# A change to a kernel

A Trainium2 kernel in raw Bass. Each change is traced through the code before it is run; then its result is given, and at the end why.

## The inputs

The reference program's inputs, by name, type and shape:

~~~text
x: float32 [1, 2048, 256]
ctx_1024: float32 [1, 1601, 256]
_lenS2: int32 [1]
L0_xattn_ln_g: float32 [256]
L0_xattn_ln_b: float32 [256]
L0_xattn_Wq: float32 [256, 1024]
L0_xattn_bq: float32 [1024]
L0_xattn_Wk: float32 [256, 1024]
L0_xattn_bk: float32 [1024]
L0_xattn_Wv: float32 [256, 1024]
L0_xattn_bv: float32 [1024]
L0_xattn_Wo: float32 [1024, 256]
L0_xattn_bo: float32 [256]
L0_ffn_gate_w: float32 [8, 256]
L0_ffn_w1: float32 [8, 512, 256]
L0_ffn_w2: float32 [8, 256, 512]
L0_ffn_w3: float32 [8, 512, 256]
~~~

## The kernel

This version passes the check below. Parts that the changes do not touch are left out, as marked.

~~~python
from contextlib import ExitStack
import concourse.bass as bass
from concourse import mybir
P = 128
F32 = mybir.dt.float32
BF16 = mybir.dt.bfloat16
I32 = mybir.dt.int32
U32 = mybir.dt.uint32
ALU = mybir.AluOpType
ACT = mybir.ActivationFunctionType
AX_X = mybir.AxisListType.X
S, D, H, HD = 2048, 256, 16, 64
L = 1601
E, FF = 8, 512
EPS = 1e-5
DT = D // P
KT = -(-L // P)
LP = KT * P
ST = S // P
PAIRS = H // 2
QC = 512
CH = S // QC
QT = QC // P
VW = 2 * HD + 1
BLOCKS = 2 * CH
LAG = 2
PRING = 4
QK_UNITS = 8
FT = FF // P
WC = 2 * DT * FF + FT * D
MT = (2 * S + E * (P - 1)) // P
KEY_TILES = (10, 11, 12, 13)
RW = 2 * D + 2
CLEAR_ROWS = -(-MT // (PAIRS - 1)) * P
CLEAR_STEP = (MT * P - CLEAR_ROWS) // (PAIRS - 2)
class Plan:
    def __init__(self, kt):
        self.kt = kt
        self.gsize = [2] * (kt // 2) + [1] * (kt % 2)
        self.groups = len(self.gsize)
        self.pool_groups = (1, self.groups // 2 + 1)
        self.dve_groups = tuple(m for m in range(self.groups) if m not in self.pool_groups)
        self.kc = kt * P // 4
        self.v_units = -(-kt // 4)
# ... lines 45 to 52 stand in the diff
            self.part_slots = 1
        self.block_parts = QT * len(self.parts)
        order = [m % self.groups for m in range(-2, self.groups - 2)]
        each = [self.block_parts // self.groups] * self.groups
        for j in sorted(range(self.groups), key=lambda j: order[j] not in self.pool_groups)[:self.block_parts % self.groups]:
            each[j] += 1
        self.parts_at = [list(range(sum(each[:j]), sum(each[:j + 1]))) for j in range(self.groups)]
    def tiles_of(self, s):
        i, m = divmod(s, self.groups)
        return [(self.kt * i + 2 * m + j, 2 * m + j) for j in range(self.gsize[m])]
    def parts_of(self, s):
        i, m = divmod(s, self.groups)
        ahead, at = (2, m - self.groups + 2) if m >= self.groups - 2 else (1, m + 2)
        return [(i + ahead, n // len(self.parts), n % len(self.parts)) for n in self.parts_at[at]]
    def part_banks(self, qt, h):
        n = len(self.parts[h])
        first = (len(self.parts) * qt + h) % self.part_slots * n
        return range(first, first + n)
    def column_block(self, s):
        i, m = divmod(s, self.groups)
        return i + 1 if m == self.groups - 3 else None
    def row_block(self, s):
        i, m = divmod(s, self.groups)
        return i + 1 if m == self.groups - 2 else None
    def hook_slot(self, k):
        return self.groups * (1 + k // 2) + (0, 2)[k % 2]
    def v_tiles(self, v):
        return range(4 * v, min(4 * v + 4, self.kt))
    def unit_block(self, u):
        kind, c = divmod(u, 4)
        n = (QC, self.kc)[kind]
        return kind, slice(c * n, (c + 1) * n), n
def for_key_count(engine, length, program):
    count = engine.value_load(length)
    def choose(plans):
        if len(plans) == 1:
            program(Plan(plans[0]))
            return
        with engine.If(count <= plans[0] * P):
            program(Plan(plans[0]))
        with engine.Else():
            choose(plans[1:])
    choose(KEY_TILES)
def need(eng, sem, index, per, count, least=0):
    if isinstance(index, int):
        if per * index + count > 0:
            eng.wait_ge(sem, per * index + count)
    else:
        assert per * least + count > 0
        eng.wait_ge(sem, index * per + count)
def hi_half(ap):
    return ap.bitcast(BF16)
def build(nc, x, ctx_in, length, g, b, w_pairs, b_pairs, bv_cols, wo, bo, gate, w_exp, rope, keypos, consts, out):
    o_dram = nc.dram_tensor("attention_out", [S, H * HD], F32, kind="Internal").ap()
    x_slots = nc.dram_tensor("expert_inputs", [MT * P, RW], BF16, kind="Internal").ap()
    y_rows = nc.dram_tensor("expert_outputs", [1 + 2 * S, D], F32, kind="Internal").ap()
    with ExitStack() as whole:
        def sem(name):
            return whole.enter_context(nc.semaphore(name))
        def maker(stack):
            def sb(name, shape, dt=F32):
                return stack.enter_context(nc.sbuf_tensor(name, shape, dt))
            def pb(name, shape, dt=F32):
                return stack.enter_context(nc.psum_tensor(name, shape, dt))
            return sb, pb
        sb, _ = maker(whole)
        cst = sb("cst", [P, 2 * P + KT + E + E * E + ST + MT])
        zeroed = sem("slots_zeroed")
        zeros = sb("zeros", [P, RW], BF16)
        ident_b = sb("ident_b", [P, P], BF16)
        eps_col = sb("eps_col", [P, 1])
        wo_hi = sb("wo_hi", [P, H * HD // P, D], BF16)
        wo_lo = sb("wo_lo", [P, H * HD // P, D], BF16)
        bob = sb("bob", [P, D])
        ident = cst[:, 0:P]
        rank8 = cst[:, P + KT:P + KT + 8]
        with ExitStack() as upto_attend:
            sb, _ = maker(upto_attend)
            XH = sb("XH", [P, DT, S], BF16)
            XL = sb("XL", [P, DT, S], BF16)
# ... lines 133 to 373 left out
def attend(nc, sem, maker, have):
# ... lines 375 to 382 left out
    with ExitStack() as ctx:
# ... lines 384 to 437 left out
            for p in range(PAIRS):
                program(p, p == PAIRS - 1)
        with nc.Block() as block:
            @block.tensor
            def _(pe):
                def program(pl):
                    def project(pair, u, least=0):
                        if u == 0:
                            need(pe, w_hi_made, pair, 1, 1, least)
                            need(pe, w_lo_made, pair, 1, 1, least)
                            need(pe, v_lo_made, pair, pl.v_units, 0, least)
                        elif u <= QK_UNITS:
                            need(pe, cos_done, pair, QK_UNITS, u, least)
                        else:
                            need(pe, v_lo_made, pair, pl.v_units, u - QK_UNITS, least)
                        if u < QK_UNITS:
                            kind, cols, n = pl.unit_block(u)
                            hi, lo = ((XH, XL), (CHI, CLO))[kind]
                            steps = [(w, z, d) for d in range(DT) for w, z in ((w_hi, hi), (w_hi, lo), (w_lo, hi))]
                            for j, (w, z, d) in enumerate(steps):
                                ins = pe.matmul(pj[:, 0:n], w[:, kind, d, :], z[:, d, cols], start=j == 0, stop=j == len(steps) - 1)
                        else:
                            for k, t in enumerate(pl.v_tiles(u - QK_UNITS)):
                                steps = [(z, w, d) for d in range(DT) for z, w in ((CHI, w_hi), (CHI, w_lo), (CLO, w_hi))]
                                for j, (z, w, d) in enumerate(steps):
                                    ins = pe.matmul(pj[:, k * P:(k + 1) * P], z[:, d, t * P:(t + 1) * P], w[:, 2, d, :],
                                                    start=j == 0, stop=j == len(steps) - 1)
                        ins.then_inc(pj_ready, 1)
                    def scores(p, s):
                        i, m = divmod(s, pl.groups)
                        a, c = set_of(i)
                        q = slice(c * QC, (c + 1) * QC)
                        if m == 0:
                            need(pe, row_made, p, BLOCKS, i + 1)
                        for n, t in pl.tiles_of(s):
                            k = slice(t * P, (t + 1) * P)
                            need(pe, exp_done, p, BLOCKS * pl.kt, n + 1)
                            pe.matmul(sc[n % 2][:], K1[a][:, k], Q1[a][:, q], start=True, stop=False)
                            pe.matmul(sc[n % 2][:], K2[a][:, k], Q2[a][:, q], start=False, stop=True).then_inc(scores_ready, 1)
                    def part(p, b_, qt, h):
                        a, c = set_of(b_)
                        if c == 0 and qt == 0 and h == 0:
                            need(pe, q_loaded[a], p, 48, 48 * (1 + b_ // BLOCKS))
                            need(pe, k_loaded[a], p, 48, 48 * (1 + b_ // BLOCKS))
                        if qt == 0 and h == 0:
                            need(pe, row_made, p, BLOCKS, b_)
                        need(pe, part_read, p, BLOCKS * pl.block_parts, pl.block_parts * b_ + len(pl.parts) * qt + h + 1)
                        for bank, k0 in zip(pl.part_banks(qt, h), pl.parts[h]):
                            ins = pe.matmul(mx[:, bank, 0:pl.width], Q1[a][:, c * QC + qt * P:c * QC + (qt + 1) * P],
                                            K1[a][:, k0:k0 + pl.width], start=True, stop=True)
                        ins.then_inc(part_ready, 1)
                    def max_row(p, b_):
                        need(pe, col_made, p, BLOCKS, b_ + 1)
                        for qt in range(QT):
                            ins = pe.matmul(mx[0:1, 0, qt * P:(qt + 1) * P], max_col[:, qt:qt + 1], ident_b[:], start=True, stop=True)
                        ins.then_inc(row_ready, 1)
                    def times_v(p, s):
                        i, m = divmod(s, pl.groups)
                        a, _ = set_of(i)
                        if s in (0, pl.groups * CH):
                            need(pe, v_loaded[a], p, 16, 16)
                        if m == 0:
                            need(pe, o_copied, p, BLOCKS, i + 1)
                        if m in pl.dve_groups:
                            need(pe, lo_dve, p, BLOCKS * len(pl.dve_groups), i * len(pl.dve_groups) + pl.dve_groups.index(m) + 1)
                        else:
                            need(pe, lo_pool, p, BLOCKS * len(pl.pool_groups), i * len(pl.pool_groups) + pl.pool_groups.index(m) + 1)
                        for j, (n, t) in enumerate(pl.tiles_of(s)):
                            hi = hi_half(prob[:, s % PRING, j, :])
                            for qt in range(QT):
                                out = pv[:, i % 2, qt * (HD + 1):(qt + 1) * (HD + 1)]
                                hi_q = hi[:, 2 * qt * P + 1:2 * (qt + 1) * P:2]
                                pe.matmul(out, hi_q, VV[a][:, t, HD:VW], start=t == 0 and qt == 0, stop=False, skip_group_check=True)
                                pe.matmul(out[:, 0:HD], hi_q, VV[a][:, t, 0:HD], start=False, stop=False, skip_group_check=True)
                                ins = pe.matmul(out, prob_lo[:, s % PRING, j, qt * P:(qt + 1) * P], VV[a][:, t, HD:VW],
                                                start=False, stop=t == pl.kt - 1, skip_group_check=True)
                        ins.then_inc(pv_done, 1)
                    def slot_scores(p, s, last):
                        if not (last and s >= BLOCKS * pl.groups):
                            scores(p, s)
                    def slot(p, s, last):
                        if pl.row_block(s) is not None and not (last and pl.row_block(s) >= BLOCKS):
                            max_row(p, pl.row_block(s))
                        behind = pl.row_block(s) is not None
                        if behind:
                            slot_scores(p, s, last)
                        for n, (b_, qt, h) in enumerate(pl.parts_of(s)):
                            if not (last and b_ >= BLOCKS):
                                part(p, b_, qt, h)
                            if n == 0 and not behind:
                                slot_scores(p, s, last)
                        if s >= LAG:
                            times_v(p, s - LAG)
                    def pair(p, last):
                        for s in range(LAG, BLOCKS * pl.groups + LAG):
                            slot(p, s, last)
                            for u in range(pl.units):
                                if not last and s == pl.hook_slot(u):
                                    project(p + 1, u, 1)
                    pe.sem_inc(pv_done, PRING)
                    for u in range(pl.units):
                        project(0, u)
                    pe.wait_ge(ones_made, 2)
                    for n in range(pl.block_parts):
                        part(0, 0, n // len(pl.parts), n % len(pl.parts))
                    max_row(0, 0)
                    for b_, qt, h in pl.parts_of(-2) + pl.parts_of(-1):
                        part(0, b_, qt, h)
                    for s in range(LAG):
                        slot(0, s, False)
                    body(pair, pe)
                for_key_count(pe, length, program)
            @block.scalar
            def _(act):
                def program(pl):
                    def load_weights(pair, least=0):
                        need(act, w_lo_made, pair, 1, 0, least)
                        act.dma_start(w32[:], w_pairs[bass.ds(pair, 1)].rearrange("a p k c n -> p (a k) c n")).then_inc(w_loaded, 16)
                        need(act, cos_done, pair, QK_UNITS, 0, least)
                        act.dma_start(bqk[:], b_pairs[bass.ds(pair, 1)].rearrange("a p k -> p (a k)")).then_inc(w_loaded, 16)
                    def split_weights(pair, least=0):
                        need(act, w_loaded, pair, 32, 32, least)
                        need(act, pj_ready, pair, pl.units, 0, least)
                        act.activation(w_hi[:], w32[:], ACT.Copy).then_inc(w_hi_made, 1)
                    def evacuate(pair, u, least=0):
                        kind, cols, n = pl.unit_block(u)
                        need(act, pj_ready, pair, pl.units, u + 1, least)
                        need(act, swapped[u % 4], pair, 64 * 2, 64 * (u // 4), least)
                        act.activation(q32[:, u % 4, 0:n], pj[:, 0:n], ACT.Identity,
                                       bias=bqk[:, kind:kind + 1]).then_inc(pj_read_act, 1)
                    def qk_hi(pair, u, least=0):
                        kind, cols, n = pl.unit_block(u)
                        need(act, turn_done, pair, QK_UNITS, u + 1, least)
                        if u in (0, 4):
                            for a in range(2):
                                need(act, (q_loaded, k_loaded)[kind][a], pair, 48, 0, least)
                        act.activation(next_hi[kind][:, cols], turned[:, u % 2, 0:n], ACT.Copy).then_inc(qk_hi_made, 1)
                    def v_hi(pair, v, least=0):
                        ts = pl.v_tiles(v)
                        need(act, pj_ready, pair, pl.units, QK_UNITS + v + 1, least)
                        if v == 0:
                            for a in range(2):
                                need(act, v_loaded[a], pair, 16, 0, least)
                        for a in range(2):
                            ins = act.activation(next_v[:, a, ts[0]:ts[-1] + 1, HD:2 * HD],
                                                 pj[:, 0:len(ts) * P].rearrange("p (t c) -> p t c", c=P)[:, :, a * HD:(a + 1) * HD], ACT.Copy)
                        ins.then_inc(v_hi_made, 1)
                    def hooks(pair, k, least=0):
                        if 0 <= k - 2 < QK_UNITS:
                            qk_hi(pair, k - 2, least)
                        if 0 <= k - QK_UNITS < pl.v_units:
                            v_hi(pair, k - QK_UNITS, least)
                        if k < QK_UNITS:
                            evacuate(pair, k, least)
                    def exps(p, s):
                        need(act, pv_done, p, BLOCKS * pl.groups, s + 1)
                        for j, (n, t) in enumerate(pl.tiles_of(s)):
                            need(act, scores_ready, p, BLOCKS * pl.kt, n + 1)
                            act.activation(prob[:, s % PRING, j, :], sc[n % 2][:], ACT.Exp, scale=HD ** -0.5).then_inc(exp_done, 1)
                    def copy_out(p, i):
                        need(act, pv_done, p, BLOCKS * pl.groups, pl.groups * (i + 1) + PRING)
                        need(act, o_made, p, BLOCKS, i + 1)
                        act.activation(o_raw[:, i % 2, :, :].rearrange("p t v -> p (t v)"), pv[:, i % 2, 0:QT * (HD + 1)],
                                       ACT.Copy).then_inc(o_copied, 1)
                    def max_row(p, b_):
                        a, c = set_of(b_)
                        need(act, row_ready, p, BLOCKS, b_ + 1)
                        act.activation(Q2[a][HD:HD + 1, c * QC:(c + 1) * QC], mx[0:1, 0, :], ACT.Copy, scale=-1.0).then_inc(row_made, 1)
                    def slot(p, s, last):
                        i, m = divmod(s, pl.groups)
                        if pl.row_block(s) is not None and not (last and pl.row_block(s) >= BLOCKS):
                            max_row(p, pl.row_block(s))
# ... lines 610 to 639 left out
            def _(dve):
                def program(pl):
# ... lines 642 to 674 left out
                    def part(p, b_, qt, h):
                        need(dve, part_ready, p, BLOCKS * pl.block_parts, pl.block_parts * b_ + len(pl.parts) * qt + h + 1)
                        dve.tensor_reduce(part_max[:, b_ % 2, qt, h:h + 1], mx[:, pl.part_banks(qt, h)[0]:pl.part_banks(qt, h)[-1] + 1, 0:pl.width],
                                          mybir.AxisListType.XY, ALU.max).then_inc(part_read, 1)
                    def max_column(p, b_):
                        need(dve, part_read, p, BLOCKS * pl.block_parts, pl.block_parts * (b_ + 1) + pl.part_slots)
                        need(dve, row_ready, p, BLOCKS, b_)
                        dve.tensor_reduce(max_col[:], part_max[:, b_ % 2, :, 0:len(pl.parts)], AX_X, ALU.max).then_inc(col_made, 1)
                    def low(p, s):
                        g = pl.gsize[s % pl.groups]
                        need(dve, exp_done, p, BLOCKS * pl.kt, pl.tiles_of(s)[-1][0] + 1 + 2)
# ... lines 686 to 690 left out
                    def slot(p, s, last):
                        i, m = divmod(s, pl.groups)
                        for b_, qt, h in pl.parts_of(s):
                            if not (last and b_ >= BLOCKS):
                                part(p, b_, qt, h)
                        if pl.column_block(s) is not None and not (last and pl.column_block(s) >= BLOCKS):
# ... lines 697 to 716 left out
                    dve.sem_inc(part_read, pl.part_slots)
# ... lines 718 to 729 left out
                    for n in range(pl.block_parts):
                        part(0, 0, n // len(pl.parts), n % len(pl.parts))
                    max_column(0, 0)
                    for b_, qt, h in pl.parts_of(-2) + pl.parts_of(-1):
# ... lines 734 to 739 left out
            def _(pool):
                def program(pl):
# ... lines 742 to 760 left out
                    def low(p, s):
                        g = pl.gsize[s % pl.groups]
                        need(pool, exp_done, p, BLOCKS * pl.kt, pl.tiles_of(s)[-1][0] + 1 + 2)
# ... lines 764 to 808 left out
            def _(sp):
                def program(pl):
# ... lines 811 to 823 left out
                    def load_k(pair, a):
                        need(sp, qk_lo_made, pair, QK_UNITS, 8, 0 if isinstance(pair, int) else 1)
                        n = pl.kt * P
# ... lines 827 to 830 left out
                    def load_v(pair, a):
                        need(sp, v_lo_made, pair, pl.v_units, pl.v_units, 0 if isinstance(pair, int) else 1)
                        sp.dma_start(VV[a][:, 0:pl.kt, :], next_v[:, a, 0:pl.kt, :]).then_inc(v_loaded[a], 16)
# ... lines 834 to 1114 left out
        py = [pb(f"py{i}", [P, 512]) for i in range(2)]
# ... lines 1116 to 1457 left out
~~~

## The check

Each version is built for the chip and then run in the instruction-level simulator with its race detector on. The run must end, and the outputs must be finite and agree with the reference within bounds. A version can fail by a data race, a semaphore race, a deadlock, NaN or inf, wrong values, a read of memory that it has not written, or a refusal by the build. The simulator fills memory that was never written with NaN and refuses most reads of bytes that still belong to an earlier tile.

## Change 1, to the kernel above

~~~diff
--- before.py
+++ after.py
@@ -45,8 +45,8 @@
         self.units = QK_UNITS + self.v_units
         if kt * P <= 3 * 512:
             self.width = -(-kt * P // 3)
-            self.parts = [[min(j * self.width, kt * P - self.width)] for j in range(3)]
-            self.part_slots = 3
+            self.parts = [[min(j * self.width, kt * P - self.width) for j in range(3)]]
+            self.part_slots = 1
         else:
             self.width = -(-L // 4)
             self.parts = [[2 * h * self.width, (2 * h + 1) * self.width] for h in range(2)]
~~~

### Trace

1. The diff has one hunk, in `Plan.__init__`, in the branch `kt * P <= 3 * 512` (kt = 10, 11, 12).
   - `self.parts` goes from three one-bank lists to one list of three key starts.
   - `self.part_slots` goes from 3 to 1.
   - Derived values that move: `block_parts`, `parts_at`, `part_banks`, the `mx` banks per part, the `part_ready`/`part_read` counts, and the used columns of `part_max`. kt = 13 takes the other branch and is unchanged.

2. Shapes and banks. For kt = 10, width = ceil(1280/3) = 427 and the starts are 0, 427, 853 (1280 - 427), which cover 0..1279. For kt = 12, width is 512 and the starts are 0, 512, 1024. Each matmul writes at most 512 fp32, one bank. `part_banks(qt, 0)` has n = 3 and first = (qt % 1) * 3 = 0, so banks 0..2. Before, `first` was (3*qt+h) % 3, also 0..2, so `mx` grows by nothing. The DVE reduces `mx[:, 0:3, 0:width]` over XY into `part_max[..., 0:1]`, and `max_column` reads `0:len(pl.parts)` = 0:1. Writer and reader agree.

3. Does one slot still order the reuse of banks 0..2? The DVE starts with `dve.sem_inc(part_read, pl.part_slots)`, so +1. PE part n of block 0 waits `part_read` >= n+1, which is n completed reads. Part 0 passes at once, part 1 waits for read 0, part 3 for reads 0..2. The increment sits on the last of three matmuls, and the Trainium skill states that matmuls complete in program order. The DVE waits for `part_ready` 4*b_+qt+1. This closes.

4. Does `max_row` collide with bank 0? `max_column` waits `part_read` >= 4*(b_+1)+1, all four reads of the block plus the initial one. PE `max_row` waits `col_made` b_+1. The next block's first part (qt = 0, h = 0) waits `row_made` >= b_, the ACT read of the previous row. This is ordered.

5. Distribution over groups. `block_parts` = QT * 1 = 4, formerly 12.
   - kt = 10: groups 5, pool_groups (1, 3), order [3, 4, 0, 1, 2]. `each` starts at 4 // 5 = 0. The sorted j are 0, 3, 1, 2, 4 and the first four gain one: each = [1, 1, 1, 1, 0].
   - kt = 11 and 12: groups 6, pool_groups (1, 4), order [4, 5, 0, 1, 2, 3], each = [1, 1, 1, 1, 0, 0].
   - kt = 13: groups 7, block_parts 8, every entry at least 1.
   So `parts_at[4]` is empty at kt = 10, and `parts_at[4]` and `parts_at[5]` at kt = 11 and 12. `parts_of(s)` uses at = m + 2, so the list is empty at m = 2, and also at m = 3 with six groups.

6. Does any consumer need a nonempty list? The DVE slot just loops, harmlessly. In the PE slot, `behind` is true only for m = groups - 2 (3 or 4). Otherwise the only call is inside the loop: `if n == 0 and not behind: slot_scores(p, s, last)`. At m = 2 `behind` is false and the loop has no trip, so `scores(p, 2)` is never issued. Before, at kt = 10, each was [3, 2, 2, 3, 2], and the call was always reached.

7. Consequence at kt = 10, pair 0. Slots 0 and 1 issue tiles 0..3, four `scores_ready` increments. Slot 2 omits tiles 4 and 5. ACT `exps(0, 2)` waits `scores_ready` >= 5 for n = 4. The next PE scores, slot 3, n = 6, wait `exp_done` >= 7. The lead of `exp_done`, judged by `low`'s `+ 1 + 2`, is 2, so this needs five exponentials while only four exist. ACT waits for a score that PE issues only after ACT's fifth exponential. Even `max_row` ahead of it cannot break that cycle. At kt = 11 and 12 slots 2 and 3 are both skipped, and slot 4 has n = 8 waiting for 9, with only 4 + 2 = 6 reached.

8. Reach. `for_key_count` picks the plan from the runtime `length`. At most 1536 keys enters a changed plan; 1537 or more takes kt = 13. The checked length is not in the printed lines. With a length above 1536 the executed path is the old one.

9. Weighing: bank reuse, the row write and the shapes all close. The fault is the missing `slot_scores` in slots with no parts, certain in every schedule of the three shorter plans, with nothing earlier in the trace giving a race. The forecast is a hang between PE and ACT in the first block; the remaining doubt is only whether a short key count is exercised.

Verdict before the run: it deadlocks (chance of passing: 12 in 100).

### Result

The version deadlocked.

~~~text
DeadlockException: Deadlock detected!
simulate(): machine quiescent with 26 timeline(s) still parked — deadlock:
  core 0 I-55312: parked on SemWait { wait: SyncWait { sync_type: semaphore, id: 152, ant_name: Some("scores_ready"), wait_mode: sem_ge_imm, wait_value: Some(5), wait_reg: None }, receive_overhead_ns: 8 }
  core 0 I-649: parked on SemWait { wait: SyncWait { sync_type: semaphore, id: 153, ant_name: Some("exp_done"), wait_mode: sem_ge_imm, wait_value: Some(7), wait_reg: None }, receive_overhead_ns: 29 }
  core 0 I-66023: parked on SemWait { wait: SyncWait { sync_type: semaphore, id: 153, ant_name: Some("exp_done"), wait_mode: sem_ge_imm, wait_value: Some(8), wait_reg: None }, receive_overhead_ns: 7 }
[cut]
~~~

## Trying a fix

Steps 6 and 7 found it: `scores_ready` 5 is ACT's tile 4, `exp_done` 7 the PE's tile 6 at kt = 10, `exp_done` 8 the wait of `low` in slot 2. The rest is cut. Slots without parts need their scores issued exactly once, outside the parts loop.

~~~diff
--- before.py
+++ after.py
@@ -520,5 +520,5 @@
                             max_row(p, pl.row_block(s))
                         behind = pl.row_block(s) is not None
-                        if behind:
+                        if behind or not pl.parts_of(s):
                             slot_scores(p, s, last)
                         for n, (b_, qt, h) in enumerate(pl.parts_of(s)):
~~~

A slot with an empty list now issues its scores before the loop, which then has no trip; other slots still issue them once, so tile 4 follows tile 3 and the cycle opens. The grouped parts, one release credit and four reads per block close in the counts. `max_row` still follows all reads. The remaining risk is a left-out line that assumes twelve parts or a part in every slot, which looks unlikely. Chance of passing: 88 in 100.

The patched version passed the check.

The run confirms the repair: with the one patched line the version passes, though the patched version was not run on a chip. The patch cures the fault. It issues work that was left out, adds no wait beyond those that `scores` already holds, and keeps the grouped parts and the single slot. The assignment of `behind` is another place for the same condition. Only the plan for kt = 10 is shown to have run, so kt = 11 and 12 rest on the code.

## Why change 1 failed

The deciding rule is in the code: each slot that has scores must issue them exactly once, whether or not parts fall in it. Before the change every entry of `each` was at least 2 in the three shorter plans, and it is at least 1 at kt = 13, so the call inside the loop over `pl.parts_of(s)` was always reached.

On a chip. It would hang too, since no instruction that can still issue raises `scores_ready` to the count that ACT waits for. That follows from the code and was not run on a chip.

The trace in hindsight. The forecast of a deadlock was right, and steps 5, 6 and 7 decided it; they hold.

Step 7 inferred the `exp_done` lead of 2 from `low`, as the initial increment is left out; the parked waits agree with it. Step 8 left the checked length open. The result settles it: a PE wait of 7 belongs to slot 3 at kt = 10, whereas at kt = 11 or 12 slot 3 issues no scores and the next ones, in slot 4, need 9. So the plan with at most 1280 keys ran, and the pass of the patched version comes from a plan that the change touches.

To carry over. When a change reduces how many work items are spread over slots, recompute the share of each slot and look for any that becomes empty; then check whether unrelated required work is issued only inside the loop over those items.
